# First full version of a two-layer Mamba kernel (row scan, then forward and backward scans) with a hand-built slot plan and manual semaphores on all five engines

A Trainium2 kernel in raw Bass, reviewed for correctness before it was run.

## The reference

~~~python
import numpy as np
import jax
import jax.numpy as jnp
def _softmax(x, axis=-1):
    return jax.nn.softmax(x, axis=axis)
def _gelu(x):
    return jax.nn.gelu(x, approximate=True)
def _silu(x):
    return jax.nn.silu(x)
def _sigmoid(x):
    return jax.nn.sigmoid(x)
def _layernorm(x, axis=-1, eps=1e-05):
    m = jnp.mean(x, axis=axis, keepdims=True)
    v = jnp.var(x, axis=axis, keepdims=True)
    return (x - m) / jnp.sqrt(v + eps)
def _scatter_add(tgt, idx, src, axis=0):
    return tgt.at[idx].add(src)
def _segment_sum(src, seg, n):
    return jax.ops.segment_sum(src, seg, n)
kernel_name = 'mk_conv_seq_d2_conv_nchw192_r2_380ab9'
def setup_inputs(seed: int=0):
    np.random.seed(seed)
    _w = jnp.asarray
    def _rec_inputs():
        import jax
        import jax.numpy as jnp
        _gk = jax.random.key(seed)
        x = -0.0001538 + 1 * jax.random.normal(jax.random.fold_in(_gk, 1), (8, 96, 32, 32), jnp.float32)
        return x
    x = _rec_inputs()
    def _L0_conv_setup():
        import jax, jax.numpy as jnp
        import numpy as np
        from jax import lax
        D_MODEL, D_STATE, D_CONV, EXPAND = (96, 16, 4, 2)
        D_INNER = EXPAND * D_MODEL
        DT_RANK = (D_MODEL + 15) // 16
        def _mamba(u, W_in, conv_w, conv_b, W_x, W_dt, b_dt, A_log, D, W_out):
            b, l, _ = u.shape
            xz = u @ W_in
            xr, z = jnp.split(xz, 2, axis=-1)
            xc = lax.conv_general_dilated(xr.transpose(0, 2, 1), conv_w, (1,), [(D_CONV - 1, 0)], dimension_numbers=('NCH', 'OIH', 'NCH'), feature_group_count=D_INNER)
            x = jax.nn.silu((xc + conv_b[None, :, None]).transpose(0, 2, 1))
            x_dbl = x @ W_x
            dt, Bm, Cm = jnp.split(x_dbl, [DT_RANK, DT_RANK + D_STATE], axis=-1)
            delta = jax.nn.softplus(dt @ W_dt + b_dt)
            A = -jnp.exp(A_log)
            def step(h, inp):
                d_t, B_t, x_t, C_t = inp
                dA = jnp.exp(d_t[..., None] * A)
                h = dA * h + (d_t * x_t)[..., None] * B_t[:, None, :]
                y = jnp.einsum('bdn,bn->bd', h, C_t)
                return (h, y)
            h0 = jnp.zeros((b, D_INNER, D_STATE), u.dtype)
            _, ys = lax.scan(step, h0, (delta.transpose(1, 0, 2), Bm.transpose(1, 0, 2), x.transpose(1, 0, 2), Cm.transpose(1, 0, 2)))
            y = ys.transpose(1, 0, 2) + x * D
            y = y * jax.nn.silu(z)
            return y @ W_out
        key = jax.random.key(seed)
        ks = jax.random.split(key, 12)
        B, C, H, W = (8, D_MODEL, 32, 32)
        s = lambda *sh: 1.0 / np.sqrt(sh[0])
        inp = {'x': jax.random.normal(ks[0], (B, C, H, W), jnp.float32), 'W_in': jax.random.normal(ks[1], (D_MODEL, 2 * D_INNER), jnp.float32) * s(D_MODEL), 'conv_w': jax.random.normal(ks[2], (D_INNER, 1, D_CONV), jnp.float32) * s(D_CONV), 'conv_b': jax.random.normal(ks[3], (D_INNER,), jnp.float32) * 0.02, 'W_x': jax.random.normal(ks[4], (D_INNER, DT_RANK + 2 * D_STATE), jnp.float32) * s(D_INNER), 'W_dt': jax.random.normal(ks[5], (DT_RANK, D_INNER), jnp.float32) * s(DT_RANK), 'b_dt': jax.random.normal(ks[6], (D_INNER,), jnp.float32) * 0.02, 'A_log': jnp.log(jnp.broadcast_to(jnp.arange(1, D_STATE + 1, dtype=jnp.float32), (D_INNER, D_STATE))), 'D': jnp.ones((D_INNER,), jnp.float32), 'W_out': jax.random.normal(ks[7], (D_INNER, D_MODEL), jnp.float32) * s(D_INNER), 'ln_g': jnp.ones((D_MODEL,), jnp.float32), 'ln_b': jnp.zeros((D_MODEL,), jnp.float32)}
        return inp
    _L0_conv_all = _L0_conv_setup()
    _L0_conv_in = {k: v for k, v in _L0_conv_all.items() if k in ('W_in', 'conv_w', 'conv_b', 'W_x', 'W_dt', 'b_dt', 'A_log', 'D', 'W_out', 'ln_g', 'ln_b')}
    del _L0_conv_all
    def _L1_conv_setup():
        import jax, jax.numpy as jnp
        import numpy as np
        DIM = 96
        D_STATE = 16
        D_CONV = 4
        EXPAND = 2
        D_INNER = EXPAND * DIM
        DT_RANK = DIM // 16
        def _silu(x):
            return x * jax.nn.sigmoid(x)
        def _causal_conv(x, w, b):
            L = x.shape[1]
            xp = jnp.pad(x, ((0, 0), (D_CONV - 1, 0), (0, 0)))
            y = sum((xp[:, k:k + L, :] * w[:, k] for k in range(D_CONV)))
            return y + b
        def _selective_scan(x, dt, Bm, Cm, A, D):
            Bsz, L, di = x.shape
            ds = A.shape[1]
            def step(h, inp):
                x_t, dt_t, B_t, C_t = inp
                dA = jnp.exp(dt_t[:, :, None] * A)
                h = dA * h + dt_t[:, :, None] * B_t[:, None, :] * x_t[:, :, None]
                y = jnp.einsum('bds,bs->bd', h, C_t)
                return (h, y)
            h0 = jnp.zeros((Bsz, di, ds), x.dtype)
            xs = (jnp.swapaxes(x, 0, 1), jnp.swapaxes(dt, 0, 1), jnp.swapaxes(Bm, 0, 1), jnp.swapaxes(Cm, 0, 1))
            _, ys = jax.lax.scan(step, h0, xs)
            return jnp.swapaxes(ys, 0, 1) + x * D
        def _mamba(x_seq, W_in, conv_w, conv_b, W_xproj, W_dt, b_dt, A_log, D, W_out):
            xz = x_seq @ W_in
            x, z = (xz[..., :D_INNER], xz[..., D_INNER:])
            x = _silu(_causal_conv(x, conv_w, conv_b))
            proj = x @ W_xproj
            dt = jax.nn.softplus(proj[..., :DT_RANK] @ W_dt + b_dt)
            Bm = proj[..., DT_RANK:DT_RANK + D_STATE]
            Cm = proj[..., DT_RANK + D_STATE:]
            A = -jnp.exp(A_log)
            y = _selective_scan(x, dt, Bm, Cm, A, D)
            return y * _silu(z) @ W_out
        key = jax.random.key(seed)
        ks = jax.random.split(key, 8)
        B, C, H, W = (4, DIM, 32, 32)
        x = jax.random.normal(ks[0], (B, C, H, W), dtype=jnp.float32)
        s_in = 1.0 / np.sqrt(DIM)
        s_xp = 1.0 / np.sqrt(D_INNER)
        s_dt = 1.0 / np.sqrt(DT_RANK)
        params = {'x': x, 'ln_g': jnp.ones((DIM,), jnp.float32), 'ln_b': jnp.zeros((DIM,), jnp.float32), 'W_in': jax.random.normal(ks[1], (DIM, 2 * D_INNER), jnp.float32) * s_in, 'conv_w': jax.random.normal(ks[2], (D_INNER, D_CONV), jnp.float32) * 0.5, 'conv_b': jnp.zeros((D_INNER,), jnp.float32), 'W_xproj': jax.random.normal(ks[3], (D_INNER, DT_RANK + 2 * D_STATE), jnp.float32) * s_xp, 'W_dt': jax.random.normal(ks[4], (DT_RANK, D_INNER), jnp.float32) * s_dt, 'b_dt': jax.random.normal(ks[5], (D_INNER,), jnp.float32) * 0.5 - 4.0, 'A_log': jnp.log(jnp.broadcast_to(jnp.arange(1, D_STATE + 1, dtype=jnp.float32), (D_INNER, D_STATE))) + 0.0, 'D': jnp.ones((D_INNER,), jnp.float32), 'W_out': jax.random.normal(ks[6], (D_INNER, DIM), jnp.float32) * s_xp}
        return params
    _L1_conv_all = _L1_conv_setup()
    _L1_conv_in = {k: v for k, v in _L1_conv_all.items() if k in ('ln_g', 'ln_b', 'W_in', 'conv_w', 'conv_b', 'W_xproj', 'W_dt', 'b_dt', 'A_log', 'D', 'W_out')}
    del _L1_conv_all
    return {'x': x, 'L0_conv_W_in': _L0_conv_in['W_in'], 'L0_conv_conv_w': _L0_conv_in['conv_w'], 'L0_conv_conv_b': _L0_conv_in['conv_b'], 'L0_conv_W_x': _L0_conv_in['W_x'], 'L0_conv_W_dt': _L0_conv_in['W_dt'], 'L0_conv_b_dt': _L0_conv_in['b_dt'], 'L0_conv_A_log': _L0_conv_in['A_log'], 'L0_conv_D': _L0_conv_in['D'], 'L0_conv_W_out': _L0_conv_in['W_out'], 'L0_conv_ln_g': _L0_conv_in['ln_g'], 'L0_conv_ln_b': _L0_conv_in['ln_b'], 'L1_conv_ln_g': _L1_conv_in['ln_g'], 'L1_conv_ln_b': _L1_conv_in['ln_b'], 'L1_conv_W_in': _L1_conv_in['W_in'], 'L1_conv_conv_w': _L1_conv_in['conv_w'], 'L1_conv_conv_b': _L1_conv_in['conv_b'], 'L1_conv_W_xproj': _L1_conv_in['W_xproj'], 'L1_conv_W_dt': _L1_conv_in['W_dt'], 'L1_conv_b_dt': _L1_conv_in['b_dt'], 'L1_conv_A_log': _L1_conv_in['A_log'], 'L1_conv_D': _L1_conv_in['D'], 'L1_conv_W_out': _L1_conv_in['W_out']}
def reference(x, L0_conv_W_in, L0_conv_conv_w, L0_conv_conv_b, L0_conv_W_x, L0_conv_W_dt, L0_conv_b_dt, L0_conv_A_log, L0_conv_D, L0_conv_W_out, L0_conv_ln_g, L0_conv_ln_b, L1_conv_ln_g, L1_conv_ln_b, L1_conv_W_in, L1_conv_conv_w, L1_conv_conv_b, L1_conv_W_xproj, L1_conv_W_dt, L1_conv_b_dt, L1_conv_A_log, L1_conv_D, L1_conv_W_out):
    import jax
    import jax.numpy as jnp
    def _L0_conv_ref(x, W_in, conv_w, conv_b, W_x, W_dt, b_dt, A_log, D, W_out, ln_g, ln_b):
        import jax, jax.numpy as jnp
        import numpy as np
        from jax import lax
        D_MODEL, D_STATE, D_CONV, EXPAND = (96, 16, 4, 2)
        D_INNER = EXPAND * D_MODEL
        DT_RANK = (D_MODEL + 15) // 16
        def _mamba(u, W_in, conv_w, conv_b, W_x, W_dt, b_dt, A_log, D, W_out):
            b, l, _ = u.shape
            xz = u @ W_in
            xr, z = jnp.split(xz, 2, axis=-1)
            xc = lax.conv_general_dilated(xr.transpose(0, 2, 1), conv_w, (1,), [(D_CONV - 1, 0)], dimension_numbers=('NCH', 'OIH', 'NCH'), feature_group_count=D_INNER)
            x = jax.nn.silu((xc + conv_b[None, :, None]).transpose(0, 2, 1))
            x_dbl = x @ W_x
            dt, Bm, Cm = jnp.split(x_dbl, [DT_RANK, DT_RANK + D_STATE], axis=-1)
            delta = jax.nn.softplus(dt @ W_dt + b_dt)
            A = -jnp.exp(A_log)
            def step(h, inp):
                d_t, B_t, x_t, C_t = inp
                dA = jnp.exp(d_t[..., None] * A)
                h = dA * h + (d_t * x_t)[..., None] * B_t[:, None, :]
                y = jnp.einsum('bdn,bn->bd', h, C_t)
                return (h, y)
            h0 = jnp.zeros((b, D_INNER, D_STATE), u.dtype)
            _, ys = lax.scan(step, h0, (delta.transpose(1, 0, 2), Bm.transpose(1, 0, 2), x.transpose(1, 0, 2), Cm.transpose(1, 0, 2)))
            y = ys.transpose(1, 0, 2) + x * D
            y = y * jax.nn.silu(z)
            return y @ W_out
        B, C, H, W = x.shape
        seq = x.transpose(0, 2, 3, 1).reshape(B * H, W, C)
        y = _mamba(seq, W_in, conv_w, conv_b, W_x, W_dt, b_dt, A_log, D, W_out)
        y = y.reshape(B, H, W, C)
        mu = y.mean(-1, keepdims=True)
        var = y.var(-1, keepdims=True)
        y = (y - mu) * lax.rsqrt(var + 1e-05) * ln_g + ln_b
        return y.transpose(0, 3, 1, 2)
    def _L1_conv_ref(x, ln_g, ln_b, W_in, conv_w, conv_b, W_xproj, W_dt, b_dt, A_log, D, W_out):
        import jax, jax.numpy as jnp
        import numpy as np
        DIM = 96
        D_STATE = 16
        D_CONV = 4
        EXPAND = 2
        D_INNER = EXPAND * DIM
        DT_RANK = DIM // 16
        def _silu(x):
            return x * jax.nn.sigmoid(x)
        def _causal_conv(x, w, b):
            L = x.shape[1]
            xp = jnp.pad(x, ((0, 0), (D_CONV - 1, 0), (0, 0)))
            y = sum((xp[:, k:k + L, :] * w[:, k] for k in range(D_CONV)))
            return y + b
        def _selective_scan(x, dt, Bm, Cm, A, D):
            Bsz, L, di = x.shape
            ds = A.shape[1]
            def step(h, inp):
                x_t, dt_t, B_t, C_t = inp
                dA = jnp.exp(dt_t[:, :, None] * A)
                h = dA * h + dt_t[:, :, None] * B_t[:, None, :] * x_t[:, :, None]
                y = jnp.einsum('bds,bs->bd', h, C_t)
                return (h, y)
            h0 = jnp.zeros((Bsz, di, ds), x.dtype)
            xs = (jnp.swapaxes(x, 0, 1), jnp.swapaxes(dt, 0, 1), jnp.swapaxes(Bm, 0, 1), jnp.swapaxes(Cm, 0, 1))
            _, ys = jax.lax.scan(step, h0, xs)
            return jnp.swapaxes(ys, 0, 1) + x * D
        def _mamba(x_seq, W_in, conv_w, conv_b, W_xproj, W_dt, b_dt, A_log, D, W_out):
            xz = x_seq @ W_in
            x, z = (xz[..., :D_INNER], xz[..., D_INNER:])
            x = _silu(_causal_conv(x, conv_w, conv_b))
            proj = x @ W_xproj
            dt = jax.nn.softplus(proj[..., :DT_RANK] @ W_dt + b_dt)
            Bm = proj[..., DT_RANK:DT_RANK + D_STATE]
            Cm = proj[..., DT_RANK + D_STATE:]
            A = -jnp.exp(A_log)
            y = _selective_scan(x, dt, Bm, Cm, A, D)
            return y * _silu(z) @ W_out
        B, C, H, W = x.shape
        xh = jnp.transpose(x, (0, 2, 3, 1))
        mu = xh.mean(-1, keepdims=True)
        var = xh.var(-1, keepdims=True)
        xn = (xh - mu) * jax.lax.rsqrt(var + 1e-05) * ln_g + ln_b
        x_seq = xn.reshape(B, H * W, C)
        mparams = (W_in, conv_w, conv_b, W_xproj, W_dt, b_dt, A_log, D, W_out)
        out_fwd = _mamba(x_seq, *mparams)
        out_bwd = jnp.flip(_mamba(jnp.flip(x_seq, 1), *mparams), 1)
        out = out_fwd + out_bwd
        return jnp.transpose(out, (0, 2, 1)).reshape(B, C, H, W)
    def _gn(v, G=32, eps=1e-05):
        B_, C_, H_, W_ = v.shape
        g = v.reshape(B_, G, C_ // G, H_, W_)
        m = jnp.mean(g, axis=(2, 3, 4), keepdims=True)
        s = jnp.var(g, axis=(2, 3, 4), keepdims=True)
        return ((g - m) / jnp.sqrt(s + eps)).reshape(v.shape)
    def _ln_c(v, eps=1e-06):
        m = jnp.mean(v, axis=1, keepdims=True)
        s = jnp.var(v, axis=1, keepdims=True)
        return (v - m) / jnp.sqrt(s + eps)
    def _ln_t(v, eps=1e-05):
        m = jnp.mean(v, axis=-1, keepdims=True)
        s = jnp.var(v, axis=-1, keepdims=True)
        return (v - m) / jnp.sqrt(s + eps)
    def _to_tokens(v):
        B_, C_, H_, W_ = v.shape
        return v.reshape(B_, C_, H_ * W_).transpose(0, 2, 1)
    def _from_tokens(t, like):
        B_, C_, H_, W_ = like.shape
        return t.transpose(0, 2, 1).reshape(B_, C_, H_, W_)
    x = _L0_conv_ref(x, L0_conv_W_in, L0_conv_conv_w, L0_conv_conv_b, L0_conv_W_x, L0_conv_W_dt, L0_conv_b_dt, L0_conv_A_log, L0_conv_D, L0_conv_W_out, L0_conv_ln_g, L0_conv_ln_b)
    x = _L1_conv_ref(x, L1_conv_ln_g, L1_conv_ln_b, L1_conv_W_in, L1_conv_conv_w, L1_conv_conv_b, L1_conv_W_xproj, L1_conv_W_dt, L1_conv_b_dt, L1_conv_A_log, L1_conv_D, L1_conv_W_out)
    return x
_drawn_inputs = setup_inputs
def setup_inputs(seed=0):
    import zlib
    import numpy as np
    out = dict(_drawn_inputs(seed))
    spreads = {'L0_conv_D': (1.0, 0.2),
     'L0_conv_ln_g': (1.0, 0.2),
     'L0_conv_ln_b': (0.0, 0.1),
     'L1_conv_ln_g': (1.0, 0.2),
     'L1_conv_ln_b': (0.0, 0.1),
     'L1_conv_conv_b': (0.0, 0.1),
     'L1_conv_D': (1.0, 0.2)}
    factors = {'L0_conv_b_dt': 2.691}
    for name, (base, spread) in spreads.items():
        noise = np.random.default_rng([zlib.crc32(name.encode()), seed]).standard_normal(out[name].shape)
        drawn = base * np.exp(spread * noise) if base else spread * noise
        out[name] = jnp.asarray(drawn.astype(out[name].dtype))
    for name, factor in factors.items():
        out[name] = (out[name] * factor).astype(out[name].dtype)
    return out
~~~

## The kernel

A first version; none has passed the check yet.

The kernel runs the whole two-layer block on one core, two images at a time, as twelve scan items of 48 steps: three channel tiles by sixteen states. While one item scans, the projections, convolution, gates and layer norms of its neighbours fill fixed slots of its steps. B and C are split into three bf16 parts and broadcast by selector matmuls, states are summed by an identity matmul into PSUM, and the backward scan reads reversed views. Row boundaries are cut by setting delta to a huge value, and buffers such as `io`, `xr` and `yv` are reused between stages to fit SBUF.

~~~python
import numpy as np
import concourse.bass as bass
from concourse import mybir
from contextlib import ExitStack
B, C, H, W = 8, 96, 32, 32
T = H * W
DI = 2 * C
NS = 16
RANK = C // 16
TAPS = 4
P = 128
DM = DI - P
PAIRS = B // 2
HALF = T // 2
BIG = 1.0e34
LN_CAP = 1.0e13
EPS = 1e-5
ROWS, FWD, BWD = "rows", "fwd", "bwd"
LAYER = {ROWS: 0, FWD: 1, BWD: 1}
TILES = 3
STEPS = TILES * NS
RING = 4
_cols, _at = {}, 0
for _name, _n in [("w_xr", 3 * P), ("w_z", 3 * P), ("w_dbl", 3 * P), ("w_dt", 3 * P), ("w_out", 3 * C),
                  ("small", 2 * 7), ("a_log", 2 * NS)]:
    for _layer in range(2):
        _cols[_name, _layer] = (_at, _n)
        _at += _n
for _name, _n in [("ident", P), ("mean", C), ("sel", 2 * NS), ("split", 2), ("ln", 4)]:
    _cols[_name, None] = (_at, _n)
    _at += _n
NCOL = _at
def fills_prep(kind, pair, first=0):
    out = []
    for u in range(6):
        out.append((u, "xr", u))
    for k in range(TILES):
        for m in range(TAPS - 1):
            out.append((2 + 2 * k + m, "conv", 3 * k + m))
        for j in range(2):
            out.append((5 + 2 * k + j, "tanh", 2 * k + j))
            out.append((6 + 2 * k + j, "silu", 2 * k + j))
        out.append((10 + k, "skip", k))
    for c in range(4):
        out.append((12 + c, "dbl", c))
        out.append((13 + c, "split_hi", c))
        out.append((14 + c, "split_mid", c))
        out.append((15 + c, "split_lo", c))
        out.append((16 + c, "bc_in", c))
    for n, u in enumerate((0, 1, 4, 5)):
        out.append((17 + n, "dt", u))
    for u in (2, 3):
        out.append((31 + u, "dt", u))
    for k, at in ((0, (19, 23, 24, 25)), (2, (21, 23, 25, 27)), (1, (35, 37, 38, 39))):
        out += [(at[0], "dt_cap", k), (at[1], "dt_ln", k), (at[2], "dt_max", k), (at[3], "u", k)]
    if kind != BWD:
        for u in range(6):
            out.append((38 + u, "z", u))
            out.append((39 + u, "gate", u))
    return [(s, name, kind, pair, i) for s, name, i in sorted(out, key=lambda x: x[0])]
def fills_post(kind, pair):
    out = [(0, "gated", 0), (1, "gated", 1), (4, "gated", 2)]
    for c in range(4):
        out.append((6 + c - (kind == ROWS), "w_out", c))
    if kind == ROWS:
        for c in range(4):
            out.append((9 + c, "mean", c))
            out.append((11 + c, "square", c))
            out.append((13 + c, "var", c))
            out.append((28 + 2 * (c // 2), "mean", 4 + c))
            out.append((29 + 2 * (c // 2), "square", 4 + c))
            out.append((30 + c, "var", 4 + c))
        for r, at in ((0, (23, 25, 27)), (1, (37, 39, 41))):
            out.append((at[0], "rstd", r))
            for b in range(2):
                out.append((at[1] + 2 * b, "norm", 2 * r + b))
                out.append((at[2] + 2 * b, "affine", 2 * r + b))
    return [(s, name, kind, pair, i) for s, name, i in sorted(out, key=lambda x: x[0])]
BANKED = {"xr", "z", "dbl", "dt", "w_out", "mean", "var"}
def plan():
    def item(kind, pair, *fills, drain=False):
        slots = [[] for _ in range(STEPS)]
        for f in fills:
            for s, *job in f:
                slots[s].append(tuple(job))
        return {"kind": kind, "pair": pair, "slots": slots, "drain": drain}
    def alone(*fills):
        jobs = sorted((x for f in fills for x in f), key=lambda x: x[0])
        return {"kind": None, "slots": [[tuple(x[1:]) for x in jobs]]}
    load = lambda pair, slot: [(slot, "load", ROWS, pair, 0)]
    parts = [
        alone(load(0, -1), fills_prep(ROWS, 0)),
        item(ROWS, 0, load(1, 0), [(s + 1 if s < 3 else s, *r) for s, *r in fills_prep(ROWS, 1)], drain=True),
        alone(fills_post(ROWS, 0)),
    ]
    for p in range(1, PAIRS):
        fills = [fills_prep(FWD, p - 1)] + ([fills_post(BWD, p - 2)] if p > 1 else [])
        parts.append(item(ROWS, p, *reversed(fills)))
        fills = [fills_post(ROWS, p), fills_prep(BWD, p - 1)]
        if p + 1 < PAIRS:
            fills.append(load(p + 1, 20))
        parts.append(item(FWD, p - 1, *fills))
        parts.append(item(BWD, p - 1, fills_prep(ROWS, p + 1) if p + 1 < PAIRS else fills_prep(FWD, p)))
    parts.append(item(FWD, PAIRS - 1, fills_post(BWD, PAIRS - 2), fills_prep(BWD, PAIRS - 1)))
    parts.append(item(BWD, PAIRS - 1, drain=True))
    parts.append(alone(fills_post(BWD, PAIRS - 1)))
    step = unit = 0
    for part in parts:
        part["step"] = step
        if part["kind"]:
            step += STEPS
        for slot in part["slots"]:
            for n, (name, kind, pair, i) in enumerate(slot):
                takes = name in BANKED and not (name == "xr" and kind == BWD)
                slot[n] = (name, kind, pair, i, unit if takes else None)
                unit += takes
    return parts
def build_program(nc, x, wpack, out):
    f32, bf16 = mybir.dt.float32, mybir.dt.bfloat16
    ALU, ACT = mybir.AluOpType, mybir.ActivationFunctionType
    PARTS = plan()
    ITEMS = [p for p in PARTS if p["kind"]]
    ALL_STEPS = STEPS * len(ITEMS)
    with ExitStack() as ctx:
        sb = lambda name, shape, dt=f32: ctx.enter_context(nc.sbuf_tensor(name, shape, dt))
        ps = lambda name, shape: ctx.enter_context(nc.psum_tensor(name, shape, f32))
        sem = lambda name: ctx.enter_context(nc.semaphore(name))
        wp = sb("wp", [P, NCOL])
        sel = sb("sel", [C, 2, NS], bf16)
        sel_m = sb("sel_m", [C, NS, 2, P // 2], bf16)
        io = sb("io", [C, 2, T])
        x1 = sb("x1", [C, 2, T])
        xr = sb("xr", [P, TILES, T])
        xs = sb("xs", [P, TILES, T])
        th = sb("th", [P, 2, HALF])
        yv = {k: sb(f"yv_{k}", [P, TILES, T]) for k in (ROWS, FWD)}
        sz = {k: sb(f"sz_{k}", [P, TILES, T]) for k in (ROWS, FWD)}
        delta_ab = sb("delta_ab", [P, 2, T])
        u_ab = sb("u_ab", [P, 2, T])
        delta_m = {k: sb(f"delta_{k}", [P, T]) for k in LAYER}
        u_m = {k: sb(f"u_{k}", [P, T]) for k in LAYER}
        b_in = {k: sb(f"b_{k}", [C, T], bf16) for k in LAYER}
        c_in = {k: sb(f"c_{k}", [C, T], bf16) for k in LAYER}
        dbl = sb("dbl", [P, 4, HALF])
        part_hi = sb("part_hi", [C, HALF], bf16)
        part_mid = sb("part_mid", [C, HALF], bf16)
        parts3 = sb("parts3", [C, HALF], bf16)
        ring = sb("ring", [P, RING, T])
        c_ring = sb("c_ring", [P, 2, T])
        a_ring = sb("a_ring", [P, 2, T])
        eps = sb("eps", [C, 1])
        neg_a = sb("neg_a", [P, 2, 2 * NS])
        b_ps, c_ps, y_ps = ps("b_ps", [P, T]), ps("c_ps", [P, T]), ps("y_ps", [P, T])
        bank = ps("bank", [P, 2, HALF])
        def col(name, layer=None):
            at, n = _cols[name, layer]
            return wp[:, at:at + n]
        ident = col("ident")
        small = [col("small", l).rearrange("p (m c) -> p m c", m=2) for l in range(2)]
        other = lambda kind, pair: FWD if kind == ROWS and pair == 0 else kind
        delta_of = lambda kind, pair, k: delta_ab[:, k, :] if k < 2 else delta_m[other(kind, pair)][:, :]
        u_of = lambda kind, pair, k: u_ab[:, k, :] if k < 2 else u_m[other(kind, pair)][:, :]
        def y_name(kind, pair):
            if kind == ROWS:
                return FWD if pair == 0 else ROWS
            return ROWS if pair == PAIRS - 1 else FWD
        yv_of = lambda kind, pair, k: yv[y_name(kind, pair)][:, k, :]
        sz_of = lambda kind, pair, k: sz[y_name(kind, pair)][:, k, :]
        half = lambda ap, j: ap[:, j * HALF:(j + 1) * HALF]
        m_of = lambda k: 0 if k < 2 else 1
        squares = lambda b: xr[0:C, b, :]
        s_sel, s_w, s_const, s_nega = sem("sel_made"), sem("weights_in"), sem("constants_ready"), sem("a_made")
        b_ready, b_used = sem("b_ready"), sem("b_used")
        c_ready, c_copied = sem("c_ready"), sem("c_copied")
        a_ready, h_ready = sem("a_ready"), sem("h_ready")
        g_ready, g_summed, y_taken = sem("g_ready"), sem("g_summed"), sem("y_taken")
        bank_full = [sem(f"bank{i}_full") for i in range(2)]
        bank_free = [sem(f"bank{i}_free") for i in range(2)]
        K = {n: {k: sem(f"{n}_{k}") for k in LAYER} for n in (
            "xr_ready", "conv_done", "tanh_ready", "silu_done", "skip_done", "dbl_ready", "hi_done",
            "mid_ready", "lo_done", "bc_loaded", "dt_ready", "dt_capped", "dt_logged", "dt_done", "u_done", "set_ready")}
        z_tanh = {k: sem(f"z_tanh_{k}") for k in (ROWS, FWD)}
        gate_done = {k: sem(f"gate_done_{k}") for k in (ROWS, FWD)}
        gated_done = {k: sem(f"gated_done_{k}") for k in (ROWS, BWD)}
        x_loaded, wout_done, out_ready, out_stored = sem("x_loaded"), sem("wout_done"), sem("out_ready"), sem("out_stored")
        mean_done, square_done, var_done = sem("mean_done"), sem("square_done"), sem("var_done")
        logged, rstd_done, norm_done, affine_done = sem("logged"), sem("rstd_done"), sem("norm_done"), sem("affine_done")
        block = ctx.enter_context(nc.Block())
        def wait(eng, s, value):
            if value > 0:
                eng.wait_ge(s, value)
        def step_at(g):
            it = ITEMS[g // STEPS]
            s = g % STEPS
            return it["kind"], it["pair"], s // NS, s % NS
        def walk(slot_begin, look_ahead, slot_mid, job, drained):
            for n, part in enumerate(PARTS):
                if not part["kind"]:
                    for j in part["slots"][0]:
                        job(*j)
                    continue
                g0 = part["step"]
                if not PARTS[n - 1]["kind"]:
                    look_ahead(g0)
                for s in range(STEPS):
                    g = g0 + s
                    pending = not (s < 2 and not PARTS[n - 1]["kind"])
                    slot_begin(g, pending)
                    if not (part["drain"] and s == STEPS - 1):
                        look_ahead(g + 1)
                    slot_mid(g)
                    for j in part["slots"][s]:
                        job(*j)
                    drained(g, pending, part["drain"] and s == STEPS - 1)
        nothing = lambda *_: None
        @block.sync
        def _(sp):
            sp.dma_start(wp[:, :], wpack).then_inc(s_w, 16)
            def job(name, kind, pair, i, unit):
                if name == "load":
                    wait(sp, z_tanh[ROWS], 6 * pair)
                    wait(sp, out_stored, 64 * (pair - 2))
                    for b in range(2):
                        sp.dma_start(io[:, b, :], x[2 * pair + b]).then_inc(x_loaded, 16)
                elif name == "bc_in":
                    b, j = i // 2, i % 2
                    k2 = other(kind, pair)
                    wait(sp, K["lo_done"][kind], 4 * pair + i + 1)
                    for dst, at in ((b_in, 0), (c_in, 3 * NS)):
                        sp.dma_start(half(dst[k2][b * 3 * NS:(b + 1) * 3 * NS, :], j),
                                     parts3[at:at + 3 * NS, :]).then_inc(K["bc_loaded"][kind], 16)
                elif name == "w_out" and kind == BWD:
                    b, j = i // 2, i % 2
                    wait(sp, out_ready, 4 * pair + i + 1)
                    sp.dma_start(half(out[2 * pair + b], j), half(io[:, b, :], j)).then_inc(out_stored, 16)
            walk(nothing, nothing, nothing, job, nothing)
            sp.wait_ge(out_stored, 64 * PAIRS)
        @block.tensor
        def _(pe):
            pe.wait_ge(s_w, 16)
            pe.wait_ge(s_const, 1)
            def pick(k, n):
                if k < 2:
                    return sel[:, k, n:n + 1].to_broadcast([C, P])
                return sel_m[:, n, :, :].rearrange("p b c -> p (b c)")
            def look_ahead(g):
                if g >= ALL_STEPS:
                    return
                kind, pair, k, n = step_at(g)
                k2 = other(kind, pair)
                if g % STEPS == 0:
                    pe.wait_ge(K["bc_loaded"][kind], 16 * 8 * (pair + 1))
                wait(pe, b_used, g)
                for j in range(2):
                    last = nc.tensor.matmul(half(b_ps[:, :], j), pick(k, n), half(b_in[k2][:, :], j), start=True, stop=True)
                last.then_inc(b_ready, 1)
                wait(pe, c_copied, g)
                for j in range(2):
                    last = nc.tensor.matmul(half(c_ps[:, :], j), pick(k, n), half(c_in[k2][:, :], j), start=True, stop=True)
                last.then_inc(c_ready, 1)
            def sum_state(g):
                n = g % NS
                pe.wait_ge(g_ready, g + 1)
                for j in range(2):
                    if n == 0:
                        wait(pe, y_taken, 2 * (g // NS - 1) + j + 1)
                    last = nc.tensor.matmul(half(y_ps[:, :], j), ident, half(ring[:, g % RING, :], j),
                                            start=(n == 0), stop=(n == NS - 1))
                last.then_inc(g_summed, 1)
            def drained(g, pending, drain):
                if pending:
                    sum_state(g - 2)
                if drain:
                    sum_state(g - 1)
                    sum_state(g)
            def product(unit, rows, terms):
                wait(pe, bank_free[unit % 2], unit // 2)
                for n, (w, m) in enumerate(terms):
                    last = nc.tensor.matmul(bank[0:rows, unit % 2, :], w, m, start=(n == 0), stop=(n == len(terms) - 1))
                last.then_inc(bank_full[unit % 2], 1)
            def by_batch(name, layer, cols, rows=P):
                w = col(name, layer).rearrange("p (v c) -> p v c", v=3)
                return [w[0:rows, v, :] for v in range(3)]
            def job(name, kind, pair, i, unit):
                layer = LAYER[kind]
                k, j = i // 2, i % 2
                if name in ("xr", "z") and unit is not None:
                    src = io if kind == ROWS else x1
                    if name == "xr" and i == 0:
                        if kind == ROWS:
                            pe.wait_ge(x_loaded, 32 * (pair + 1))
                        else:
                            pe.wait_ge(affine_done, 4 * (pair + 1))
                    w = by_batch("w_xr" if name == "xr" else "w_z", layer, P, C)
                    if k < 2:
                        product(unit, P, [(w[0], half(src[:, k, :], j))])
                    else:
                        product(unit, P, [(w[1 + b], half(src[:, b, :], j)) for b in range(2)])
                elif name == "dbl":
                    if i == 0:
                        pe.wait_ge(K["silu_done"][kind], 6 * (pair + 1))
                    w = by_batch("w_dbl", layer, P)
                    product(unit, P, [(w[0], half(xs[:, k, :], j)), (w[1 + k], half(xs[:, 2, :], j))])
                elif name == "dt":
                    if i in (0, 2):
                        pe.wait_ge(K["hi_done"][kind], 4 * (pair + 1))
                    w = by_batch("w_dt", layer, P)
                    if k < 2:
                        product(unit, P, [(w[0], dbl[:, 2 * k + j, :])])
                    else:
                        product(unit, P, [(w[1 + b], dbl[:, 2 * b + j, :]) for b in range(2)])
                elif name == "w_out":
                    if i == 0:
                        pe.wait_ge(gated_done[kind], 3 * (pair + 1))
                    w = by_batch("w_out", layer, C)
                    product(unit, C, [(w[0], half(yv_of(kind, pair, k), j)), (w[1 + k], half(yv_of(kind, pair, 2), j))])
                elif name == "mean":
                    r, c = i // 4, i % 4
                    if r == 0:
                        pe.wait_ge(wout_done, 4 * pair + c + 1)
                    else:
                        pe.wait_ge(affine_done, 4 * pair + c // 2 + 1)
                    product(unit, C, [(col("mean")[0:C, :], half(x1[:, c // 2, :], c % 2))])
                elif name == "var":
                    c = i % 4
                    pe.wait_ge(square_done, 8 * pair + i + 1)
                    product(unit, C, [(col("mean")[0:C, :], half(squares(c // 2), c % 2))])
            walk(nothing, look_ahead, nothing, job, drained)
        @block.scalar
        def _(act):
            act.wait_ge(s_w, 16)
            for layer in range(2):
                nc.scalar.activation(neg_a[:, layer, :], col("a_log", layer), ACT.Exp).then_inc(s_nega, 1)
            act.wait_ge(s_const, 2)
            def look_ahead(g):
                if g >= ALL_STEPS:
                    return
                kind, pair, k, n = step_at(g)
                if n == 0:
                    act.wait_ge(K["set_ready"][kind], 3 * pair + (1, 3, 2)[k])
                wait(act, h_ready, g - 1)
                nc.scalar.activation(a_ring[:, g % 2, :], delta_of(kind, pair, k), ACT.Exp,
                                     scale=neg_a[:, LAYER[kind], m_of(k) * NS + n:m_of(k) * NS + n + 1]).then_inc(a_ready, 1)
                act.wait_ge(c_ready, g + 1)
                wait(act, g_ready, g - 1)
                nc.scalar.activation(c_ring[:, g % 2, :], c_ps[:, :], ACT.Copy).then_inc(c_copied, 1)
            def full(unit):
                act.wait_ge(bank_full[unit % 2], unit // 2 + 1)
                return bank[:, unit % 2, :]
            def job(name, kind, pair, i, unit):
                layer = LAYER[kind]
                k, j = i // 2, i % 2
                sm = small[layer]
                if name == "xr":
                    src = half(xr[:, k, :], j)
                    if unit is not None:
                        src = full(unit)
                        nc.scalar.activation(half(xr[:, k, :], j), src, ACT.Copy)
                    done = nc.scalar.activation(half(xs[:, k, :], j), src, ACT.Identity,
                                                scale=sm[:, m_of(k), 3:4], bias=sm[:, m_of(k), 4:5])
                    done.then_inc(K["xr_ready"][kind], 1)
                    if unit is not None:
                        act.wait_ge(K["xr_ready"][kind], 6 * pair + i + 1)
                        act.sem_inc(bank_free[unit % 2], 1)
                elif name == "tanh":
                    act.wait_ge(K["conv_done"][kind], 9 * pair + 3 * (k + 1))
                    wait(act, K["silu_done"][kind], 6 * pair + i - 1 if i >= 2 else 0)
                    nc.scalar.activation(th[:, i % 2, :], half(xs[:, k, :], j), ACT.Tanh).then_inc(K["tanh_ready"][kind], 1)
                elif name == "skip" and kind != BWD:
                    act.wait_ge(K["silu_done"][kind], 6 * pair + 2 * (i + 1))
                    nc.scalar.activation(yv_of(kind, pair, i), xs[:, i, :], ACT.Identity,
                                         scale=sm[:, m_of(i), 6:7]).then_inc(K["skip_done"][kind], 1)
                elif name == "z":
                    src = full(unit)
                    if i < 2:
                        act.wait_ge(K["silu_done"][kind], 6 * (pair + 1))
                    else:
                        act.wait_ge(gate_done[kind], 6 * pair + i - 1)
                    nc.scalar.activation(half(sz_of(kind, pair, k), j), src, ACT.Copy)
                    nc.scalar.activation(th[:, i % 2, :], src, ACT.Tanh, scale=0.5).then_inc(z_tanh[kind], 1)
                    act.wait_ge(z_tanh[kind], 6 * pair + i + 1)
                    act.sem_inc(bank_free[unit % 2], 1)
                elif name == "dbl":
                    src = full(unit)
                    wait(act, K["hi_done"][kind], 4 * pair + i if i else 0)
                    nc.scalar.activation(part_hi[:, :], src[0:C, :], ACT.Copy)
                    nc.scalar.activation(dbl[:, i, :], src, ACT.Copy).then_inc(K["dbl_ready"][kind], 1)
                    act.wait_ge(K["dbl_ready"][kind], 4 * pair + i + 1)
                    act.sem_inc(bank_free[unit % 2], 1)
                elif name == "split_mid":
                    act.wait_ge(K["hi_done"][kind], 4 * pair + i + 1)
                    wait(act, K["lo_done"][kind], 4 * pair + i if i else 0)
                    nc.scalar.activation(part_mid[:, :], dbl[0:C, i, :], ACT.Copy).then_inc(K["mid_ready"][kind], 1)
                elif name == "dt":
                    src = full(unit)
                    if k < 2 and pair + (kind != ROWS):
                        act.wait_ge(b_used, scanning[0] + NS * (k + 1))
                    nc.scalar.activation(half(u_of(kind, pair, k), j), src, ACT.Identity, bias=sm[:, m_of(k), 5:6])
                    nc.scalar.activation(half(delta_of(kind, pair, k), j), src, ACT.Exp,
                                         bias=sm[:, m_of(k), 5:6]).then_inc(K["dt_ready"][kind], 1)
                    seen = {0: 1, 1: 2, 4: 3, 5: 4, 2: 5, 3: 6}[i]
                    act.wait_ge(K["dt_ready"][kind], 6 * pair + seen)
                    act.sem_inc(bank_free[unit % 2], 1)
                elif name == "dt_ln":
                    seen = {0: 1, 2: 2, 1: 3}[i]
                    act.wait_ge(K["dt_capped"][kind], 3 * pair + seen)
                    nc.scalar.activation(delta_of(kind, pair, i), delta_of(kind, pair, i), ACT.Ln,
                                         bias=1.0).then_inc(K["dt_logged"][kind], 1)
                elif name == "w_out":
                    src = full(unit)
                    dst = half((x1 if kind == ROWS else io)[:, k, :], j)
                    s, n = (wout_done, 4 * pair + i + 1) if kind == ROWS else (out_ready, 4 * pair + i + 1)
                    nc.scalar.activation(dst, src[0:C, :], ACT.Copy).then_inc(s, 1)
                    act.wait_ge(s, n)
                    act.sem_inc(bank_free[unit % 2], 1)
                elif name == "square":
                    c = i % 4
                    act.wait_ge(mean_done, 8 * pair + i + 1)
                    nc.scalar.activation(half(squares(c // 2), c % 2), half(x1[:, c // 2, :], c % 2),
                                         ACT.Square).then_inc(square_done, 1)
                elif name == "var":
                    c = i % 4
                    src = full(unit)
                    nc.scalar.activation(half(squares(c // 2), c % 2), src[0:C, :], ACT.Copy).then_inc(var_done, 1)
                    act.wait_ge(var_done, 8 * pair + i + 1)
                    act.sem_inc(bank_free[unit % 2], 1)
                elif name == "rstd":
                    nc.scalar.activation(xr[0:C, 0:2, :], xr[0:C, 0:2, :], ACT.Ln, bias=eps[:, :]).then_inc(logged, 1)
                    act.wait_ge(logged, 2 * pair + i + 1)
                    nc.scalar.activation(xr[0:C, 0:2, :], xr[0:C, 0:2, :], ACT.Exp, scale=-0.5).then_inc(rstd_done, 1)
                elif name == "affine":
                    r, b = i // 2, i % 2
                    act.wait_ge(norm_done, 4 * pair + i + 1)
                    ln = col("ln")
                    nc.scalar.activation(x1[:, b, :], x1[:, b, :], ACT.Identity, scale=ln[0:C, 2 * r:2 * r + 1],
                                         bias=ln[0:C, 2 * r + 1:2 * r + 2]).then_inc(affine_done, 1)
            scanning = [0]
            def slot_begin(g, pending):
                scanning[0] = g // STEPS * STEPS
            walk(slot_begin, look_ahead, nothing, job, nothing)
        @block.vector
        def _(dve):
            dve.wait_ge(s_w, 16)
            nc.vector.memset(eps[:, :], EPS)
            nc.vector.tensor_copy(sel[:, :, :], col("sel")[0:C, :].rearrange("p (b n) -> p b n", b=2)).then_inc(s_sel, 1)
            dve.wait_ge(s_sel, 1)
            for b in range(2):
                last = nc.vector.tensor_copy(sel_m[:, :, b, :],
                                             sel[:, b, :].rearrange("p (n o) -> p n o", o=1).to_broadcast([C, NS, P // 2]))
            last.then_inc(s_const, 1)
            dve.wait_ge(s_nega, 2)
            for layer in range(2):
                w = small[layer][:, :, 0:5]
                nc.vector.tensor_scalar(w, w, 0.5, None, ALU.mult)
                wo = col("w_out", layer)
                nc.vector.tensor_scalar(wo, wo, 0.5, None, ALU.mult)
            last = nc.vector.tensor_scalar(neg_a[:, :, :], neg_a[:, :, :], -1.0, None, ALU.mult)
            last.then_inc(s_const, 1)
            def look_ahead(g):
                if g >= ALL_STEPS:
                    return
                kind, pair, k, n = step_at(g)
                if n == 0:
                    dve.wait_ge(K["set_ready"][kind], 3 * pair + (1, 3, 2)[k])
                wait(dve, g_summed, g - RING + 1)
                dve.wait_ge(b_ready, g + 1)
                nc.vector.tensor_tensor(ring[:, g % RING, :], u_of(kind, pair, k), b_ps[:, :], ALU.mult).then_inc(b_used, 1)
            def take(tile):
                it = ITEMS[tile // TILES]
                kind, pair, k = it["kind"], it["pair"], tile % TILES
                dve.wait_ge(K["skip_done"][kind], 3 * pair + k + 1)
                if kind == FWD:
                    dve.wait_ge(K["skip_done"][BWD], 3 * pair + k + 1)
                if kind == BWD:
                    dve.wait_ge(y_taken, 2 * (tile - TILES + 1))
                dve.wait_ge(g_summed, NS * (tile + 1))
                for j in range(2):
                    y = half(yv_of(kind, pair, k), j)
                    nc.vector.tensor_tensor(y, y, half(y_ps[:, :], j), ALU.add).then_inc(y_taken, 1)
            def slot_begin(g, pending):
                if g % NS == 2 and g >= NS and (pending or g % STEPS > 2):
                    if not (g % STEPS == 2 and not follows[g // STEPS]):
                        take(g // NS - 1)
            follows = [PARTS[PARTS.index(it) - 1]["kind"] is not None for it in ITEMS]
            def slot_mid(g):
                kind, pair, k, n = step_at(g)
                dve.wait_ge(a_ready, g + 1)
                dve.wait_ge(b_used, g + 1)
                a, h = a_ring[:, g % 2, :], ring[:, g % RING, :]
                if kind == BWD:
                    a, h = a[:, ::-1], h[:, ::-1]
                nc.vector.tensor_tensor_scan(out=h, data0=a, data1=h, initial=0.0,
                                             op0=ALU.mult, op1=ALU.add).then_inc(h_ready, 1)
            def drained(g, pending, drain):
                if drain:
                    take(g // NS)
            def job(name, kind, pair, i, unit):
                layer = LAYER[kind]
                k, j = i // 2, i % 2
                sm = small[layer]
                if name == "conv":
                    k, m = i // 3, i % 3
                    d = TAPS - 1 - m
                    if m == 0:
                        dve.wait_ge(K["xr_ready"][kind], 6 * pair + 2 * (k + 1))
                    wait(dve, K["conv_done"][kind], 9 * pair + i if m else 0)
                    acc, src = xs[:, k, :], xr[:, k, :]
                    if kind == ROWS:
                        acc = acc.rearrange("p (s t) -> p s t", t=W)[:, :, d:W]
                        src = src.rearrange("p (s t) -> p s t", t=W)[:, :, 0:W - d]
                    elif kind == FWD:
                        acc, src = acc[:, d:T], src[:, 0:T - d]
                    else:
                        acc, src = acc[:, 0:T - d], src[:, d:T]
                    nc.vector.scalar_tensor_tensor(out=acc, in0=src, scalar=sm[:, m_of(k), m:m + 1], in1=acc,
                                                   op0=ALU.mult, op1=ALU.add).then_inc(K["conv_done"][kind], 1)
                elif name == "silu":
                    dve.wait_ge(K["tanh_ready"][kind], 6 * pair + i + 1)
                    v = half(xs[:, k, :], j)
                    nc.vector.scalar_tensor_tensor(out=v, in0=th[:, i % 2, :], scalar=1.0, in1=v,
                                                   op0=ALU.add, op1=ALU.mult).then_inc(K["silu_done"][kind], 1)
                elif name == "skip" and kind == BWD:
                    dve.wait_ge(K["skip_done"][FWD], 3 * pair + i + 1)
                    dve.wait_ge(K["silu_done"][kind], 6 * pair + 2 * (i + 1))
                    y = yv_of(kind, pair, i)
                    nc.vector.scalar_tensor_tensor(out=y, in0=xs[:, i, :], scalar=sm[:, m_of(i), 6:7], in1=y,
                                                   op0=ALU.mult, op1=ALU.add).then_inc(K["skip_done"][kind], 1)
                elif name == "gate":
                    dve.wait_ge(z_tanh[kind], 6 * pair + i + 1)
                    v = half(sz_of(kind, pair, k), j)
                    nc.vector.scalar_tensor_tensor(out=v, in0=th[:, i % 2, :], scalar=1.0, in1=v,
                                                   op0=ALU.add, op1=ALU.mult).then_inc(gate_done[kind], 1)
                elif name == "split_hi":
                    dve.wait_ge(K["dbl_ready"][kind], 4 * pair + i + 1)
                    v = dbl[0:C, i, :]
                    nc.vector.scalar_tensor_tensor(out=v, in0=part_hi[:, :], scalar=col("split")[0:C, 0:1], in1=v,
                                                   op0=ALU.mult, op1=ALU.add).then_inc(K["hi_done"][kind], 1)
                elif name == "split_lo":
                    dve.wait_ge(K["mid_ready"][kind], 4 * pair + i + 1)
                    loaded = 16 * 2 * (4 * pair + i)
                    wait(dve, K["bc_loaded"][kind], loaded if i else 0)
                    nc.vector.scalar_tensor_tensor(out=parts3[:, :], in0=part_mid[:, :],
                                                   scalar=col("split")[0:C, 1:2], in1=dbl[0:C, i, :],
                                                   op0=ALU.mult, op1=ALU.add).then_inc(K["lo_done"][kind], 1)
                elif name == "dt_max":
                    seen = {0: 1, 2: 2, 1: 3}[i]
                    dve.wait_ge(K["dt_logged"][kind], 3 * pair + seen)
                    d = delta_of(kind, pair, i)
                    nc.vector.tensor_tensor(d, d, u_of(kind, pair, i), ALU.max).then_inc(K["dt_done"][kind], 1)
                elif name == "mean":
                    c = i % 4
                    dve.wait_ge(bank_full[unit % 2], unit // 2 + 1)
                    v = half(x1[:, c // 2, :], c % 2)
                    nc.vector.tensor_tensor(v, v, bank[0:C, unit % 2, :], ALU.subtract).then_inc(mean_done, 1)
                    dve.wait_ge(mean_done, 8 * pair + i + 1)
                    dve.sem_inc(bank_free[unit % 2], 1)
            walk(slot_begin, look_ahead, slot_mid, job, drained)
        @block.gpsimd
        def _(pool):
            def slot_mid(g):
                pool.wait_ge(h_ready, g + 1)
                pool.wait_ge(c_copied, g + 1)
                r = ring[:, g % RING, :]
                nc.gpsimd.tensor_tensor(r, r, c_ring[:, g % 2, :], ALU.mult).then_inc(g_ready, 1)
            def job(name, kind, pair, i, unit):
                if name == "dt_cap":
                    seen = {0: 2, 2: 4, 1: 6}[i]
                    pool.wait_ge(K["dt_ready"][kind], 6 * pair + seen)
                    d = delta_of(kind, pair, i)
                    nc.gpsimd.tensor_scalar(d, d, LN_CAP, 0.0, ALU.min, ALU.max).then_inc(K["dt_capped"][kind], 1)
                elif name == "u":
                    seen = {0: 1, 2: 2, 1: 3}[i]
                    pool.wait_ge(K["dt_done"][kind], 3 * pair + seen)
                    d = delta_of(kind, pair, i)
                    nc.gpsimd.tensor_tensor(u_of(kind, pair, i), d, xs[:, i, :], ALU.mult).then_inc(K["u_done"][kind], 1)
                    pool.wait_ge(K["u_done"][kind], 3 * pair + seen)
                    if kind == ROWS:
                        starts = d.rearrange("p (s t) -> p s t", t=W)[:, :, 0:1]
                        nc.gpsimd.memset(starts, BIG).then_inc(K["set_ready"][kind], 1)
                    else:
                        pool.sem_inc(K["set_ready"][kind], 1)
                elif name == "gated":
                    pool.wait_ge(y_taken, 2 * (tile_of(kind, pair) + i + 1))
                    pool.wait_ge(gate_done[ROWS if kind == ROWS else FWD], 6 * (pair + 1))
                    y = yv_of(kind, pair, i)
                    nc.gpsimd.tensor_tensor(y, y, sz_of(kind, pair, i), ALU.mult).then_inc(gated_done[kind], 1)
                elif name == "norm":
                    r, b = i // 2, i % 2
                    pool.wait_ge(rstd_done, 2 * pair + r + 1)
                    nc.gpsimd.tensor_tensor(x1[:, b, :], x1[:, b, :], squares(b), ALU.mult).then_inc(norm_done, 1)
            def tile_of(kind, pair):
                n = next(n for n, it in enumerate(ITEMS) if it["kind"] == kind and it["pair"] == pair)
                return TILES * n
            walk(nothing, nothing, slot_mid, job, nothing)
def pack(inputs):
    wp = np.zeros((P, NCOL), np.float32)
    def put(name, layer, a, row=0, at=0):
        c = _cols[name, layer][0] + at
        wp[row:row + a.shape[0], c:c + a.shape[1]] = a
    for layer, pre in enumerate(("L0_conv_", "L1_conv_")):
        g = lambda n: np.asarray(inputs[pre + n])
        w_in, w_x, w_dt, w_out = g("W_in"), g("W_x" if layer == 0 else "W_xproj"), g("W_dt"), g("W_out")
        for name, w in (("w_xr", w_in[:, :DI]), ("w_z", w_in[:, DI:])):
            put(name, layer, w[:, :P])
            put(name, layer, w[:, P:], 0, P)
            put(name, layer, w[:, P:], 0, 2 * P + DM)
        bb, cc, dt = w_x[:, RANK:RANK + NS], w_x[:, RANK + NS:], w_x[:, :RANK]
        w = np.concatenate([bb] * 3 + [cc] * 3 + [dt], axis=1)
        put("w_dbl", layer, w[:P])
        put("w_dbl", layer, w[P:], 0, P)
        put("w_dbl", layer, w[P:], DM, 2 * P)
        put("w_dt", layer, w_dt[:, :P], 6 * NS)
        put("w_dt", layer, w_dt[:, P:], 6 * NS, P)
        put("w_dt", layer, w_dt[:, P:], 6 * NS, 2 * P + DM)
        put("w_out", layer, w_out[:P])
        put("w_out", layer, w_out[P:], 0, C)
        put("w_out", layer, w_out[P:], DM, 2 * C)
        rows = np.concatenate([g("conv_w").reshape(DI, TAPS), g("conv_b")[:, None], g("b_dt")[:, None], g("D")[:, None]], axis=1)
        for name, a in (("small", rows), ("a_log", g("A_log"))):
            put(name, layer, a[:P])
            put(name, layer, a[P:], 0, a.shape[1])
            put(name, layer, a[P:], DM, a.shape[1])
        put("ln", None, np.stack([g("ln_g"), g("ln_b")], axis=1), 0, 2 * layer)
    put("ident", None, np.eye(P, dtype=np.float32))
    put("mean", None, np.full((C, C), 1.0 / C, np.float32))
    sel = np.zeros((C, 2, NS), np.float32)
    split = np.zeros((C, 2), np.float32)
    for b in range(2):
        for g in range(3):
            for n in range(NS):
                sel[(b * 3 + g) * NS + n, b, n] = 1.0
                split[(b * 3 + g) * NS + n] = (-1.0 if g >= 1 else 0.0, -1.0 if g == 2 else 0.0)
    put("sel", None, sel.reshape(C, 2 * NS))
    put("split", None, split)
    return wp
def kernel(**inputs):
    import concourse.bacc as bacc
    from concourse.bass_utils import run_bass_kernel_spmd
    nc = bacc.Bacc("TRN2", target_bir_lowering=False, num_devices=1)
    arrays = {"x": np.ascontiguousarray(np.asarray(inputs["x"]).reshape(B, C, T)), "wpack": pack(inputs)}
    x = nc.dram_tensor("x", (B, C, T), mybir.dt.float32, kind="ExternalInput").ap()
    wpack = nc.dram_tensor("wpack", (P, NCOL), mybir.dt.float32, kind="ExternalInput").ap()
    out = nc.dram_tensor("out", (B, C, T), mybir.dt.float32, kind="ExternalOutput").ap()
    build_program(nc, x, wpack, out)
    r = run_bass_kernel_spmd(nc, [arrays], core_ids=[0])
    return r.results[0]["out"].reshape(B, C, H, W)
~~~

## The check

The check is the build for the chip, then a run in the instruction-level simulator with its race detector on. The run must end, and the outputs must be finite and agree with the reference within bounds. The ways it can end:

A. it passes
B. a data race: two accesses to the same memory (SBUF, PSUM or DRAM) that nothing orders, a PSUM bank conflict among them
C. a semaphore race: a wait that different increments can meet, or an increment or clear that is not ordered with a wait and can change what the wait sees
D. deadlock or hang: instructions wait on each other for ever, whether the build finds the cycle, the simulator stops, or the run times out
E. NaN or inf turns up in an output or on the way
F. wrong values: finite, but they differ from the reference by more than the check allows
G. a read of memory that was never written or still holds another tile's data, or an access out of bounds
H. the build refuses the kernel: no space, an operand or instruction that the hardware rules do not allow, or a check of the builder such as low-precision accumulation
I. the chip stops the program with an error

## The review, before the run

**Space.** The SBUF tensors sum to 211,916 bytes per partition, of about 212,992 usable, so they fit narrowly. PSUM is 2+2+2+2 = 8 banks. About 82 semaphores are used.

**Scan pipeline.** `b_ps` is guarded by `wait(pe, b_used, g)` and `c_ps` by `c_copied`. Ring slot g%4 is guarded by `g_summed >= g-3`, `a_ring` by `h_ready >= g-1` and `c_ring` by `g_ready >= g-1`. `y_ps` halves lie in separate banks and are released by `y_taken`. `take` runs at step 2 of the next tile, when `drained` has already summed state g-3. The item after the drained ROWS 0 skips that `take` through `follows`. Safe.

**Deadlock.** Every wait points to an earlier place in the common order of slots. The tight slots hold: slot 13 lists `split_hi 0` before `dbl 1`, and slot 15 lists `split_lo 0` before `split_mid 1`. The out-of-order `dt` sequence 0,1,4,5,2,3 matches the `seen` maps and `(1, 3, 2)[k]`.

**Banks.** Each numbered unit is freed exactly once, by ACT or by DVE (`mean`). The next unit on that bank cannot start before that, so mixed incrementers of `bank_free` stay ordered.

**Reused scratch.**
- `xr` as `squares`: the backward convolution reads end at slot 8, and ACT has waited on `conv_done` before squaring at slot 11. Safe.
- `parts3` at i=0 has no direct wait. PE's `bc_loaded` wait at the item start reaches DVE through `b_ready`. Safe.
- `xs[1]` is read by Pool at slot 39; ACT sees `g_ready` past that before rewriting it. The shift of early slots in the first item provides the same there.
- `delta_ab` and `u_ab` wait on `b_used`. `delta_m`, `u_m`, `b_in` and `c_in` alternate by kind.
- `yv` and `sz` are rewritten only after `w_out` or `gated` has been observed.

**Least trusted: `io`.** It is both the input buffer and the output staging buffer. ACT's `w_out` job writes it for BWD with only `src = full(unit)` before `nc.scalar.activation(dst, src[0:C, :], ACT.Copy)`. SP then stores from it with `.then_inc(out_stored, 16)`. `out_stored` is waited on in only two places: `wait(sp, out_stored, 64 * (pair - 2))` in `load`, and the final `sp.wait_ge(out_stored, 64 * PAIRS)`.

- Pair 0 is stored in ROWS 2. `load(3)` waits for 64, and `x_loaded` carries that through PE to ACT before pair 1 is written in ROWS 3. Ordered.
- Pair 1 is stored in ROWS 3. Pair 2 overwrites the same halves in FWD 3 at slots 6 to 9. There is no `load(4)`, so nothing waits for `out_stored >= 128`.
- Pair 2 is stored in FWD 3 and pair 3 overwrites it in the tail. Nothing waits for 192.

The DMA's read of `io` and ACT's later write are therefore joined by no semaphore. The gap is over eighty steps, so the values would probably be right, but a detector that follows ordering should report it. Later `bc_in` DMAs leave from the same engine and are waited on, but the Trainium skill, "DMA: Bandwidth & Descriptors", says that one DMA's completion does not prove an earlier DMA of that engine complete. The version passes only if the detector takes a later `bc_in` copy's completion as covering the earlier store's read.

**Numerics.** The halved conv weights and `(tanh+1)*v` give silu; the halved `w_out` balances the doubled gate. The capped `Ln(1+e)` followed by `max` gives softplus. `BIG` makes exp zero at row starts. Reverse conv offsets and the shared z gate match the reference.

**Shapes and initialisation.** Weight blocks are zero-padded and all engine operands start at partition 0. Remaining build doubts are the `::-1` views, the stride-0 stationary operand and the narrow SBUF margin.

Chances: A 0.16, B 0.66, C 0.03, D 0.03, E 0.01, F 0.03, G 0.01, H 0.06, I 0.01.

Forecast: B

## The result

The version passed the check.

## Why

**`io`.** This is the place the review trusted least. `out_stored` does not guard the later reuses, but another chain reaches them.

- Pair 1 is stored from `io` at slots 6 to 9 of ROWS 3. At slots 16 to 19 of the same item SP issues the `bc_in` copies for FWD 2, which raise `bc_loaded`.
- PE opens item FWD 2 with `pe.wait_ge(K["bc_loaded"][kind], 16 * 8 * (pair + 1))`, and raises `c_ready` only afterwards. ACT runs `act.wait_ge(c_ready, g + 1)` on every step. It has therefore passed that point before FWD 3, where `w_out` overwrites `io` with pair 2.
- Pair 2 is stored at slots 6 to 9 of FWD 3. The `bc_in` copies for BWD 3 follow at slots 16 to 19, and PE waits for them at the start of item BWD 3. Pair 3 is written only in the tail.

The chain holds if a later SP copy's completion covers the earlier store's read. The Trainium skill page "DMA: Bandwidth & Descriptors" supports this. On one engine's queue, a completed later descriptor means that an earlier one has finished reading, and here only the read of `io` is at risk.

Both transfers also use every engine. The store has 96 rows and `bc_in` has 48, and 16 divides both. By that page's rule for engine counts, each of the 16 engines carries part of both.

A small slip could break the chain, most easily for pair 2, which has only the `bc_in` copies for BWD 3 behind it: moving `bc_in` ahead of the `w_out` slots, giving it a row count that 16 does not divide, or issuing it from another engine.

**`xr` as `squares`.** In FWD items 0 to 2, which also run the ROWS post jobs, the backward convolution reads `xr` through slot 8. ACT waits for all nine increments of `conv_done` in its `tanh` jobs at slots 9 and 10, and first squares at slot 11. `squares` covers only tiles 0 and 1, whose convolution reads end at slot 6 and are already covered by ACT's `tanh` waits at slots 5 and 7, so the margin is wider than that.

**Ring and `y_ps`.** Slot g % 4 was last used by state g-4. `wait(dve, g_summed, g - RING + 1)` requires g-3 sums, which includes that state. Each half of `y_ps` is one bank, and `2 * (g // NS - 1) + j + 1` releases the halves separately. Dropping `+ j` would let PE overwrite half 1 while VectorE still read it.

**Product banks.** ACT waits for its own completion before `act.sem_inc(bank_free[unit % 2], 1)`. Without that wait the increment could run while the read was still in progress.

**Row starts.** Pool waits on `u_done` before `nc.gpsimd.memset(starts, BIG)`. `u` is therefore formed from the true delta, and only the decay becomes zero. With decay rates of order 1 to 16 the exponent's argument stays finite. Setting `BIG` first would put about 1e34 into `u`.

**Not settled.** One pass is shown. It does not say whether the detector accepted `io` through queue order, through the `bc_loaded` chain, or by another rule. No run with that chain removed is shown, and the slips above are not run.

## On a chip

The `io` reuse rests on queue behaviour that the DMA skill page supports for these shapes, but no chip run of this kernel is shown. The skill page on ScalarE reports table errors for `Exp`, up to 165 ULP measured on trn2.

## The review in hindsight

The review forecast B, and the version passed. The step that went wrong is "The DMA's read of `io` and ACT's later write are therefore joined by no semaphore." It had looked for waits on `out_stored` only.

It then came to the chain described above, "Later `bc_in` DMAs leave from the same engine and are waited on", and dismissed it with a broad reading: one DMA's completion does not prove an earlier one complete. That was not checked against the kind of access or the number of engines. The hazard is a read followed by a write, and the page says an earlier descriptor has finished reading. The page's warning about engines concerns a later DMA on fewer engines than the earlier one.

Counting rows would have shown this before any run: 96 for the store, 48 for `parts3[at:at + 3 * NS, :]`, both on 16 engines. Following `bc_loaded` through PE's wait and `c_ready` to ACT would have weakened the suspicion, though not settled which rule the detector follows.

The review did name a condition for a pass, a detector that takes a later `bc_in` copy's completion as covering the earlier store's read, and gave it little weight. The places it called safe, among them the ring, `y_ps`, the banks and `squares`, are consistent with the pass.

## What to carry to other kernels

When a buffer seems to be reused without waiting on its own DMA semaphore, look for a later DMA from the same issuer whose completion is waited on, and follow that wait through the other engines. Then check whether the hazard is an unfinished read or an unfinished write, and whether both transfers run on the same engines, by applying the engine-count rule to the slowest dimension on both sides of each. Such cover depends on order and shape, so recheck it whenever a DMA is moved, reshaped or given to another queue. A wait on the buffer's own completion semaphore does not depend on queue order.
